# A change to a kernel

A Trainium2 kernel in raw Bass. Each change is traced through the code before it is run; then its result is given, and at the end why.

## The inputs

From the reference program:

~~~python
kernel_name = 'mk_macaron_d1_jaxref_r4_948a5a'
_drawn_inputs = setup_inputs
def setup_inputs(seed: int=0):
    np.random.seed(seed)
    _w = jnp.asarray
    def _L0_attn_setup():
        import jax, jax.numpy as jnp
        import numpy as np
        B, T, D, K = (4, 512, 512, 4)
        LN_EPS = 1e-05
        def _gated_scan(lam, z):
            b, t, d = z.shape
            k = lam.shape[0]
            a = jnp.broadcast_to(lam.astype(z.dtype), (b, t, d, k))
            zb = jnp.broadcast_to(z[..., None], (b, t, d, k))
            def combine(c1, c2):
                a1, b1 = c1
                a2, b2 = c2
                return (a1 * a2, b2 + a2 * b1)
            _, m = jax.lax.associative_scan(combine, (a, zb), axis=1)
            return m
        key = jax.random.key(seed)
        k_x, k_w = jax.random.split(key, 2)
        x = jax.random.normal(k_x, (B, T, D), dtype=jnp.float32)
        W = jax.random.normal(k_w, (D, D), dtype=jnp.float32) / np.sqrt(D)
        lam0 = jnp.asarray([0.999, 0.99, 0.9, 0.999], dtype=jnp.float32)
        lam_logit = jnp.log(lam0 / (1.0 - lam0))
        eta = jnp.asarray([1.0, 1.0, 1.0, 0.1], dtype=jnp.float32)
        gamma = jnp.ones((D,), dtype=jnp.float32)
        beta = jnp.zeros((D,), dtype=jnp.float32)
        return {'x': x, 'W': W, 'lam_logit': lam_logit, 'eta': eta, 'gamma': gamma, 'beta': beta}
    _L0_attn_in = _L0_attn_setup()
    def _L0_ffn_setup():
        import jax, jax.numpy as jnp
        import numpy as np
        DIM_IN = 512
        DIM_HIDDEN = 2048
        key = jax.random.key(seed)
        k_x, k_g, k_u, k_d = jax.random.split(key, 4)
        s_in = 1.0 / np.sqrt(DIM_IN)
        s_hid = 1.0 / np.sqrt(DIM_HIDDEN)
        x = jax.random.normal(k_x, (4, 512, DIM_IN), dtype=jnp.float32)
        w_gate = jax.random.uniform(k_g, (DIM_HIDDEN, DIM_IN), jnp.float32, -s_in, s_in)
        w_up = jax.random.uniform(k_u, (DIM_HIDDEN, DIM_IN), jnp.float32, -s_in, s_in)
        w_down = jax.random.uniform(k_d, (DIM_IN, DIM_HIDDEN), jnp.float32, -s_hid, s_hid)
        return {'x': x, 'w_gate': w_gate, 'w_up': w_up, 'w_down': w_down}
    _L0_ffn_in = _L0_ffn_setup()
    _d = {'L0_attn_x': _L0_attn_in['x'], 'L0_attn_W': _L0_attn_in['W'], 'L0_attn_lam_logit': _L0_attn_in['lam_logit'], 'L0_attn_eta': _L0_attn_in['eta'], 'L0_attn_gamma': _L0_attn_in['gamma'], 'L0_attn_beta': _L0_attn_in['beta'], 'L0_ffn_w_gate': _L0_ffn_in['w_gate'], 'L0_ffn_w_up': _L0_ffn_in['w_up'], 'L0_ffn_w_down': _L0_ffn_in['w_down']}
    _x0 = _d['L0_attn_x']
    _d['L0_attn_x'] = jax.random.normal(jax.random.fold_in(jax.random.key(seed), 1), (4, 512, 512), dtype=_x0.dtype)
    del _x0
    return _d
def setup_inputs(seed=0):
    import zlib
    import numpy as np
    out = dict(_drawn_inputs(seed))
    spreads = {'L0_attn_gamma': (1.0, 0.2), 'L0_attn_beta': (0.0, 0.1)}
    factors = {}
    for name, (base, spread) in spreads.items():
        noise = np.random.default_rng([zlib.crc32(name.encode()), seed]).standard_normal(out[name].shape)
        drawn = base * np.exp(spread * noise) if base else spread * noise
        out[name] = jnp.asarray(drawn.astype(out[name].dtype))
    for name, factor in factors.items():
        out[name] = (out[name] * factor).astype(out[name].dtype)
    return out
~~~

## The kernel

This version passes the check below. Parts that the changes do not touch are left out, as marked.

~~~python
from contextlib import ExitStack
import concourse.bass as bass
from concourse import mybir
F32 = mybir.dt.float32
F32R = mybir.dt.float32r
ALU = mybir.AluOpType
ACT = mybir.ActivationFunctionType
P = 128
EPS = 1e-5
S2, A11, S3, A12, S1, A22, S4 = range(7)
B11, B21, T2, T3, T1, T4, B22 = range(7)
def macaron_kernel(nc, x_in, w_ffn_in, w_scan_in, lam_logit_in, eta_in, gamma_in, beta_in, out):
    tiles, tokens, D = x_in.shape
    HT = w_ffn_in.shape[0]
    K = lam_logit_in.shape[0]
    DT = D // P
    ST = tokens // P
    W = DT * P
# ... lines 19 to 23 left out
    assert tokens == 512 and D == 512 and DT == ST == 4 and HT == 16 and tiles == 4 and K == 4
    with ExitStack() as ctx:
        def sb(name, shape, dt=F32):
            return ctx.enter_context(nc.sbuf_tensor(name, shape, dt))
        def sem(name):
            return ctx.enter_context(nc.semaphore(name))
        xt = sb("xt", [P, 7, 2, 2, tokens], F32R)
        zx = sb("zx", [P, 2, DT, tokens], F32R)
        hid1 = sb("hid1", [P, HT, tokens])
        hid0 = sb("hid0", [P, 2, 2, tokens], F32R)
# ... lines 34 to 39 stand in the diff
        gb = sb("gb", [P, 2, D])
        zw = sb("zw", [P, 2, W], F32R)
        ident = sb("ident", [P, P])
        lam = sb("lam", [P, K])
        lam_tmp = sb("lam_tmp", [P, 2, K])
        eta = sb("eta", [P, K])
# ... lines 46 to 55 left out
        post_mv = sb("post_mv", [P, 2, 2])
        post_ve = sb("post_ve", [P, 2])
        post_rstd = sb("post_rstd", [P, 2])
        gamma, beta = gb[:, 0, :], gb[:, 1, :]
        dn_raw = gb
        stage = [h_t[:, :, :].rearrange("p j (a n) -> p (j a) n", a=2),
                 x_tok[:, 12:16, :].rearrange("p j (a n) -> p (j a) n", a=2),
                 x_tok[:, 8:12, :].rearrange("p j (a n) -> p (j a) n", a=2)]
# ... lines 64 to 67 left out
        def made(k):
            return k - 1
        def upto(g):
            return g - 1
# ... lines 72 to 77 stand in the diff
        ps_d = [bank(f"ps_d{q}") for q in range(ST)]
        aux = bank("aux")
        d1_ps = [ps_a, ps_b, ps_c, aux]
        first_turn_ps = [ps_d[0], ps_d[1], ps_d[2], ps_d[3], ps_a, ps_b, ps_d[2], ps_d[3]]
        def by_tile(ps):
            return ps[:, :].rearrange("p (c n) -> p c n", c=DT)
# ... lines 84 to 90 left out
            return first_turn_ps[r] if k == 0 else ps_d[r % 4]
# ... lines 92 to 98 stand in the diff
            return hid1[:, 13 + si, :] if si < 2 else tmp[:, 4, :]
# ... lines 100 to 132 left out
        eta_arrived = sem("eta_arrived")
# ... lines 134 to 138 left out
        zw_stored = sem("zw_stored")
        items_stored = [sem(f"items_stored{u}") for u in range(2)]
        gua_loaded = [sem(f"gua_loaded{u}") for u in range(2)]
# ... lines 142 to 147 stand in the diff
        sums_ready = sem("sums_ready")
# ... lines 149 to 156 left out
        d_done = sem("d_done")
# ... lines 158 to 164 stand in the diff
        row_shifted = sem("row_shifted")
# ... lines 166 to 168 left out
        silu11, silu12, silu21, silu22 = sem("silu11"), sem("silu12"), sem("silu21"), sem("silu22")
# ... lines 170 to 175 stand in the diff
        dn_hi = sem("dn_hi")
# ... lines 177 to 182 left out
        zlo_ready = sem("zlo_ready")
        xlo_ready = sem("xlo_ready")
        gua_lo, gub_lo = sem("gua_lo"), sem("gub_lo")
# ... lines 186 to 191 left out
        row_x_ready = sem("row_x_ready")
        shift_ready = sem("shift_ready")
        raw_lo = sem("raw_lo")
        first_lo = sem("first_lo")
# ... lines 196 to 203 stand in the diff
            if n > 0:
                eng.wait_ge(semaphore, n)
# ... lines 206 to 209 left out
        def _(sp):
            x_v = x_in.rearrange("b (s p) d -> b p s d", p=P)
            out_v = out.rearrange("b (s p) d -> b p s d", p=P)
            def load_x_unit(r):
                sp.dma_start(x_tok[:, r, :], x_v[r // ST, :, r % ST, :]).then_inc(x_unit[r], 16)
            def load_stage(k):
# ... lines 216 to 222 left out
                elif k > 4:
                    last = 16 if k == 17 else k - 2
                    sp.wait_ge(gua_lo, made(last))
                    sp.wait_ge(gub_lo, made(last))
# ... lines 227 to 247 left out
            def keep_item(k, item):
                if item < 4:
                    sp.wait_ge(gua_lo, made(k))
                else:
                    sp.wait_ge(gub_lo, made(k))
# ... lines 253 to 257 left out
            def keep_zw(j):
                sp.wait_ge(zw_lo, j + 1)
                sp.dma_start(zw_kept[j], zw[:, :, :].bitcast(F32)).then_inc(zw_stored, 16)
# ... lines 261 to 268 left out
            def fetch_dn(n):
                if n >= 32 * PH:
# ... lines 271 to 281 stand in the diff
                sp.dma_start(out_v[b], x_tok[:, b * ST:(b + 1) * ST, :]).then_inc(out_stored, 16)
# ... lines 283 to 319 left out
            sp.dma_start(x_tok[:, 12:16, :], x_v[3]).then_inc(x_late[1], 16)
# ... lines 321 to 327 left out
            for n in range(18, 35):
# ... lines 329 to 333 left out
                if n == 29:
                    sp.dma_start(gamma, gamma_in.rearrange("(o d) -> o d", o=1).to_broadcast([P, D])
# ... lines 336 to 353 stand in the diff
                        for fetch in (fetch_a, fetch_b):
# ... lines 355 to 362 left out
                    if g + 2 < SETS * PH:
# ... lines 364 to 369 stand in the diff
                if p == 2:
                    sp.wait_ge(y1_added, 4 * p + 4)
                    store_tile(1)
            for q in range(ST):
                sp.wait_ge(y1_added, 4 * (PH - 1) + q + 1)
                sp.dma_start(out_v[3, :, q, :], x_tok[:, 3 * ST + q, :]).then_inc(out_stored, 16)
            sp.wait_ge(out_stored, 16 * 13)
        @block.scalar
        def _(act):
            def copy_p1(g):
# ... lines 380 to 389 left out
                act.copy(p1s(si), chain_bank(si)[:, :]).then_inc(p1_copied, 1)
# ... lines 391 to 455 left out
            def raw_hi_even(u):
                act.wait_ge(even_arrived[u], 16)
                act.copy(gu[:, u, A11:A12 + 1:2, 0, :], stage[u][:, 2:6:2, :]).then_inc(raw_hi, 1)
            def raw_hi_odd(u):
                act.wait_ge(odd_arrived[u], 16)
                act.copy(a21_part(u, 0), stage[u][:, 0, :]).then_inc(raw_hi, 1)
                act.copy(gu[:, u, A22, 0, :], stage[u][:, 6, :]).then_inc(raw_hi, 1)
# ... lines 463 to 466 left out
            def first_silu(name):
                act.wait_ge(plain_done, {"11": 1, "21": 2, "12": 5, "22": 6}[name])
                ps = {"11": ps_a, "21": ps_b, "12": ps_c, "22": aux}[name]
                done = {"11": silu11, "21": silu21, "12": silu12, "22": silu22}[name]
                act.activation(first_sg(name), ps[:, :], ACT.Silu).then_inc(done, 1)
            def dn_hi_of(h):
                act.wait_ge(dn_raw_arrived[h % 2], 16 * (h // 2 + 1))
                wait(act, d_done, h - 2)
                wait(act, dn_stored[h % 3], 16 * (h // 3))
                act.copy(dn[:, h % 3, 0, :], dn_raw[:, h % 2, :]).then_inc(dn_hi, 1)
            def zw_hi_of(j):
# ... lines 478 to 491 stand in the diff
                    act.wait_ge(first_lo, r + 1)
                l, s = r // 4, r % 4
                act.copy(tmp[:, 4 * l:4 * l + 4, s * P:(s + 1) * P], by_tile(turn_bank(k, r))
                         ).then_inc(placed_x, 1)
            def hi_first(r):
                act.wait_ge(turned_x, r + 1)
                act.copy(first_part(r, 0), turn_bank(0, r)[:, :].rearrange("p (o k n) -> p o k n", o=2, k=2)
                         ).then_inc(first_hi, 1)
            def hi_x(k, op):
# ... lines 501 to 508 left out
                act.copy(xt[:, op, 0, :, :], x_raw[op]).then_inc(xhi_ready, 1)
            def d1_hi(p, m):
                wait(act, d_done, 32 * p + 16 + m - 4 + 1 if m >= 4 else 32 * p)
# ... lines 512 to 517 left out
            x_v = x_in.rearrange("b (s p) d -> b p s d", p=P)
# ... lines 519 to 556 left out
            def first_quad(p):
                g, u = SETS * p, SETS * p + 1
                beside = p in (1, 2)
                copy_p1(g)
# ... lines 561 to 579 stand in the diff
            for p in range(PH):
                beside = p in (1, 2)
                if p > 0:
                    first_quad(p)
                for si in range(2, SETS):
# ... lines 585 to 589 left out
                    if up:
# ... lines 591 to 599 stand in the diff
                        silu_of(g, "11")
# ... lines 601 to 606 left out
                    if p == 0:
# ... lines 608 to 615 stand in the diff
                d1_hi(p, 1)
# ... lines 617 to 641 left out
        def _(pool):
# ... lines 643 to 660 left out
            def rstd_post(p, s):
                pool.wait_ge(post_ve_done, 8 * (p - 1) + s + 1)
                pool.tensor_tensor(post_rstd[:, s % 2:s % 2 + 1], post_ve[:, s % 2:s % 2 + 1],
                                   minus_half[:, 0:1], ALU.pow).then_inc(post_rstd_done, 1)
            def add_beta(p, v):
                pool.wait_ge(beta_arrived, 16)
                pool.wait_ge(row_z_ready, 8 * (p - 1) + v + 1)
                x = x_tok[:, 8 * ((p - 1) % 2) + v, :]
                pool.tensor_tensor(x, x, beta, ALU.add).then_inc(xb_done, 1)
            pool.memset(ident[:, :], 0.0).then_inc(const_set, 1)
# ... lines 671 to 685 left out
            sums(17)
# ... lines 687 to 703 stand in the diff
        @block.vector
        def _(dve):
            def c11(g):
# ... lines 707 to 710 left out
                dve.tensor_tensor(dst, p1s(si), p2_bank(si)[:, :], ALU.add).then_inc(c11_done, 1)
            def c22(g):
# ... lines 713 to 716 left out
                dve.tensor_tensor(dst, u3s(si), p5_bank(si)[:, :], ALU.add).then_inc(c22_done, 1)
            def c12(g):
# ... lines 719 to 722 left out
                dve.tensor_tensor(dst, u2s(si), p5_bank(si)[:, :], ALU.add).then_inc(c12_done, 1)
# ... lines 724 to 729 left out
            def gated22(g):
                p, q = g // SETS, g % SETS // 2
                dve.wait_ge(c22_done, upto(g))
                dve.wait_ge(silu22, 8 * p + q + 1)
                dve.tensor_tensor(hid1[:, 2 * q + 1, :], u3s(g % SETS), sg("22"), ALU.mult).then_inc(hid1_done, 1)
# ... lines 735 to 739 left out
            def gated21(g):
                p, q = g // SETS, g % SETS // 2
                dve.wait_ge(silu21, 8 * p + q + 1)
                dve.wait_ge(p4_done, upto(g))
                dve.tensor_tensor(sg("21"), sg("21"), chain_bank(g % SETS)[:, :], ALU.mult
                                  ).then_inc(hid21_done, 1)
# ... lines 746 to 784 left out
            def dn_lo_of(h):
                dve.wait_ge(dn_hi, h + 1)
                dve.tensor_tensor(dn[:, h % 3, 1, :], dn_raw[:, h % 2, :], dn[:, h % 3, 0, :].bitcast(F32),
                                  ALU.subtract).then_inc(dn_lo, 1)
# ... lines 789 to 792 left out
            def stats_x(k, c):
                t0 = 8 * (k % 2)
                for r in (2 * c, 2 * c + 1):
                    if k == 0:
                        dve.wait_ge(x_unit[r], 16)
                    if k == 1:
                        dve.wait_ge(x_late[r // 4], 16)
                    dve.bn_stats(lnx_st[:, r, :], x_tok[:, t0 + r, :])
                dve.drain()
                for r in (2 * c, 2 * c + 1):
                    dve.bn_aggr(lnx_mv[:, r, :], lnx_st[:, r, :]).then_inc(lnx_mv_done, 1)
                dve.wait_ge(lnx_mv_done, 8 * k + 2 * c + 2)
                dve.tensor_scalar(lnx_ve[:, 2 * c:2 * c + 2], lnx_mv[:, 2 * c:2 * c + 2, 1], EPS, None, ALU.add
                                  ).then_inc(lnx_ve_done, 1)
            def norm_x(k, r):
                dve.wait_ge(lnx_rstd_done, 4 * k + r // 2 + 1)
# ... lines 809 to 815 stand in the diff
                dve.wait_ge(first_hi, r + 1)
                dve.tensor_tensor(first_part(r, 1), turn_bank(0, r)[:, :].rearrange("p (o k n) -> p o k n", o=2, k=2),
                                  first_part(r, 0).bitcast(F32), ALU.subtract).then_inc(first_lo, 1)
            def lo_x(k, op):
                dve.wait_ge(xhi_ready, parts(k, op))
                dve.tensor_tensor(xt[:, op, 1, :, :], x_raw[op], xt[:, op, 0, :, :].bitcast(F32), ALU.subtract
                                  ).then_inc(xlo_ready, 1)
            def t_of(k, op):
                if op == T1:
                    dve.wait_ge(placed_x, 8 * k + 8)
                    dve.tensor_tensor(x_raw[T1], b12, x_raw[B11], ALU.subtract).then_inc(t_step, 1)
                if op == T2:
                    dve.wait_ge(t_step, 4 * k + 1)
                    dve.tensor_tensor(x_raw[T2], x_raw[B22], x_raw[T1], ALU.subtract).then_inc(t_step, 1)
                if op == T3:
                    dve.tensor_tensor(x_raw[T3], x_raw[B22], b12, ALU.subtract).then_inc(t_step, 1)
                if op == T4:
                    dve.wait_ge(t_step, 4 * k + 2)
                    dve.tensor_tensor(x_raw[T4], x_raw[B21], x_raw[T2], ALU.subtract).then_inc(t_step, 1)
            def stats_z(p, c):
                t0 = 8 * ((p - 1) % 2)
                for v in (2 * c, 2 * c + 1):
                    if v >= 4:
                        dve.wait_ge(y1_added, 4 * p)
                    else:
                        dve.wait_ge(y0_added, 4 * p)
                    dve.bn_stats(lnx_st[:, v, :], x_tok[:, t0 + v, :])
                dve.drain()
                for v in (2 * c, 2 * c + 1):
                    dve.bn_aggr(lnz_mv[:, v, :], lnx_st[:, v, :]).then_inc(lnz_mv_done, 1)
                dve.wait_ge(lnz_mv_done, 8 * (p - 1) + 2 * c + 2)
                dve.tensor_scalar(lnz_ve[:, 2 * c:2 * c + 2], lnz_mv[:, 2 * c:2 * c + 2, 1], EPS, None, ALU.add
# ... lines 848 to 900 stand in the diff
                dve.wait_ge(post_mv_done, n + 1)
                dve.tensor_scalar(post_ve[:, u:u + 1], post_mv[:, u, 1:2], EPS, None, ALU.add
# ... lines 903 to 910 stand in the diff
                u = s % 2
                x = x_tok[:, 8 * ((p - 1) % 2) + s, :]
# ... lines 913 to 919 stand in the diff
                dve.tensor_tensor(zx[:, 1, m % 4, :], hid1[:, m, :], zx[:, 0, m % 4, :].bitcast(F32),
# ... lines 921 to 926 stand in the diff
                if q < ST - 1:
# ... lines 928 to 964 stand in the diff
                    dn_lo_of(si)
# ... lines 966 to 981 stand in the diff
                c11(g)
                if beside:
                    norm_z(p, 0)
# ... lines 985 to 1005 stand in the diff
                gated12(u)
            def one_set(p, si):
# ... lines 1008 to 1015 left out
                if up:
                    lo0(g, 0)
                    gated22(g)
                    gated21(g)
# ... lines 1020 to 1024 left out
            def window(p):
                k = p + 1
# ... lines 1027 to 1033 stand in the diff
                    stats_x(k, 3)
                d1_lo(p, 2)
                for m in range(16):
                    if m == 0:
                        for q in range(ST):
# ... lines 1039 to 1117 left out
        def _(pe):
            def three(dst, a_hi, a_lo, b_hi, b_lo, start, stop, chained=False):
                pe.matmul(dst, a_hi, b_hi, start=start, stop=False, skip_group_check=chained)
                pe.matmul(dst, a_hi, b_lo, start=False, stop=False, skip_group_check=chained)
                return pe.matmul(dst, a_lo, b_hi, start=False, stop=stop, skip_group_check=chained)
            def six(dst, g, item, op, start):
                for k in range(2):
                    a = slice(k * P, (k + 1) * P)
                    last = three(dst[:, :], gu[:, g % 2, item, 0, a], gu[:, g % 2, item, 1, a],
# ... lines 1127 to 1220 left out
            def down0_end(p, h):
                if h == 0:
                    if p == 0:
                        pe.wait_ge(hid1_done, 2)
# ... lines 1225 to 1231 stand in the diff
                n = 32 * p + 16 + m
# ... lines 1233 to 1235 left out
                for q in range(ST):
                    if m == 0:
# ... lines 1238 to 1243 left out
                        if q == 3 and p in (1, 2):
                            pe.wait_ge(h_free, 8 * p)
                    a = slice(q * P, (q + 1) * P)
                    last = three(d1_ps[q][:, :], zx[:, 0, m % 4, a], zx[:, 1, m % 4, a], dn[:, s, 0, :],
                                 dn[:, s, 1, :], m == 0, m == HT - 1)
                    if m == HT - 1 and q < ST - 1:
                        last.then_inc(d1_last, 1)
                last.then_inc(d_done, 1)
# ... lines 1252 to 1254 left out
            def plain_part(dst, u, row, col, w_part, x_part, c=slice(0, tokens)):
                for j in range(2):
# ... lines 1257 to 1259 left out
                    for k in range(2):
                        last = pe.matmul(dst[:, c], w[:, k * P:(k + 1) * P], x[:, k, c],
# ... lines 1262 to 1264 left out
            def plain_first():
# ... lines 1266 to 1273 left out
                for h, c in enumerate(halves):
                    pe.wait_ge(first_lo, 2 * h + 2)
                    last = plain_part(ps_a, 0, 0, 0, 0, 1, c)
# ... lines 1277 to 1287 left out
            def turn_x(k, r):
                if k == 0 and r >= 4:
                    pe.wait_ge(row_shifted, r - 3)
                else:
                    pe.wait_ge(row_x_ready, 8 * k + r + 1 - (4 if k else 0))
# ... lines 1293 to 1303 left out
                for c in range(DT):
                    last = pe.transpose(ps[:, c * P:(c + 1) * P], row[:, c * P:(c + 1) * P], ident[:, :])
                last.then_inc(turned_x, 1)
            def turn_z(p, v):
                n = 8 * (p - 1)
                pe.wait_ge(row_z_ready, n + v + 1)
                if v == 0:
                    pe.wait_ge(y1_added, 4 * p)
# ... lines 1312 to 1376 stand in the diff
                turn_x(0, r)
# ... lines 1378 to 1402 left out
            def first_quad(p):
                g, u = SETS * p, SETS * p + 1
                beside = p in (1, 2)
# ... lines 1406 to 1421 left out
                if beside:
                    turn_z(p, 3)
# ... lines 1424 to 1427 left out
            for p in range(PH):
                if p > 0:
                    first_quad(p)
                for si in range(2, SETS):
# ... lines 1432 to 1444 stand in the diff
                    down0_begin(p, h)
# ... lines 1446 to 1480 left out
~~~

## The check

Each version is built for the chip and then run in the instruction-level simulator with its race detector on. The run must end, and the outputs must be finite and agree with the reference within bounds. A version can fail by a data race, a semaphore race, a deadlock, NaN or inf, wrong values, a read of memory that it has not written, or a refusal by the build. The simulator fills memory that was never written with NaN and refuses most reads of bytes that still belong to an earlier tile.

## Change 1, to the kernel above

~~~diff
--- before.py
+++ after.py
@@ -34,6 +34,8 @@
         tmp = sb("tmp", [P, 8, tokens])
         gu = sb("gu", [P, 2, 7, 2, HALF], F32R)
         dn = sb("dn", [P, 3, 2, D], F32R)
+        with nc.sbuf_tensor("zw_rows", [P, tiles * ST, D], F32R) as zw_rows:
+            pass
         x_tok = sb("x_tok", [P, tiles * ST, D])
         h_t = sb("h_t", [P, DT, tokens])
         rows = sb("rows", [P, 2, D])
@@ -72,6 +74,7 @@
         gu_kept = nc.dram_tensor("gu_kept", [SETS, P, 7, 2, HALF], F32).ap()
         dn_kept = nc.dram_tensor("dn_kept", [HT, P, 2, D], F32).ap()
         zw_kept = nc.dram_tensor("zw_kept", [DT, P, 2, W], F32).ap()
+        x_kept = nc.dram_tensor("x_kept", [2 * ST, P, D], F32).ap()
         def bank(name):
             return ctx.enter_context(nc.psum_tensor(name, [P, 512], F32))
         ps_a, ps_b, ps_c = bank("ps_a"), bank("ps_b"), bank("ps_c")
@@ -92,7 +95,14 @@
         def turn_z_bank(v):
             return ps_d[3] if v in (1, 3) else aux
         def row_z(v):
-            return rows[:, 1 if v in (1, 3, 5) else 0, :]
+            return zw[:, v % 2, :].bitcast(F32)
+        scan_sum = zw[:, 0, :].bitcast(F32)
+        post_row = zw[:, 1, :].bitcast(F32)
+        def group_rows(p):
+            return 8 * (p % 2)
+        def zw_chunk(p, k, part):
+            r = group_rows(p) + 4 * part
+            return zw_rows[:, r:r + 4, k * P:(k + 1) * P]
         def sg(name):
             return tmp[:, {"11": 0, "12": 1, "21": 2, "22": 3}[name], :]
         def p1s(si):
@@ -142,6 +152,8 @@
         gub_loaded = [sem(f"gub_loaded{u}") for u in range(2)]
         dn_loaded = [sem(f"dn_loaded{u}") for u in range(3)]
         zw_loaded = sem("zw_loaded")
+        x_stored = sem("x_stored")
+        x_back = [sem(f"x_back{b}") for b in range(2)]
         out_stored = sem("out_stored")
         const_set = sem("const_set")
         ident_ready = sem("ident_ready")
@@ -158,7 +170,6 @@
         d1_last = sem("d1_last")
         turned_x = sem("turned_x")
         turned_z = sem("turned_z")
-        turned_h = sem("turned_h")
         z_done = sem("z_done")
         exp_done = sem("exp_done")
         silu_loaded = sem("silu_loaded")
@@ -170,6 +181,7 @@
         hi0_ready = sem("hi0_ready")
         d1hi_ready = sem("d1hi_ready")
         zhi_ready = sem("zhi_ready")
+        placed_z = sem("placed_z")
         placed_x = sem("placed_x")
         xhi_ready = sem("xhi_ready")
         gua_hi, gub_hi = sem("gua_hi"), sem("gub_hi")
@@ -196,8 +208,7 @@
         row_z_ready = sem("row_z_ready")
         t_step = sem("t_step")
         scan_step = sem("scan_step")
-        z_free = sem("z_free")
-        sum_done = sem("sum_done")
+        total_done = sem("total_done")
         h_free = sem("h_free")
         post_done = sem("post_done")
         def wait(eng, semaphore, n):
@@ -271,11 +282,23 @@
                     return
                 sp.wait_ge(d_done, n - 2)
                 sp.dma_start(dn[:, n % 3, :, :].bitcast(F32), dn_kept[n % HT]).then_inc(dn_loaded[n % 3], 16)
-            def fetch_zw(i):
-                if i >= 16:
-                    return
-                wait(sp, z_done, i)
-                sp.dma_start(zw[:, :, :].bitcast(F32), zw_kept[i % DT]).then_inc(zw_loaded, 16)
+            def fetch_zw(p, j):
+                if j == 0 and p == 1:
+                    sp.wait_ge(zw_stored, 16 * DT)
+                if j == 0:
+                    sp.wait_ge(row_x_ready, 8 * p + 4)
+                    if p == 2:
+                        sp.wait_ge(x_stored, 16 * 8)
+                r = group_rows(p) + j
+                sp.dma_start(zw_rows[:, r:r + 5:4, :].bitcast(F32), zw_kept[j]).then_inc(zw_loaded, 16)
+            def keep_x(s):
+                sp.wait_ge(post_done, s + 1)
+                sp.dma_start(x_kept[s], x_tok[:, s, :]).then_inc(x_stored, 16)
+            def load_back(p, b):
+                sp.wait_ge(z_done, 8 * p)
+                r = group_rows(p) + 4 * b
+                rows_from = x_v[2 + b] if p == 1 else x_kept[4 * b:4 * b + 4].rearrange("s p d -> p s d")
+                sp.dma_start(x_tok[:, r:r + 4, :], rows_from).then_inc(x_back[b], 16)
             def store_unit(b, q):
                 sp.dma_start(out_v[b, :, q, :], x_tok[:, b * ST + q, :]).then_inc(out_stored, 16)
             def store_tile(b):
@@ -336,18 +359,18 @@
                                  ).then_inc(gamma_arrived, 16)
                     sp.dma_start(beta, beta_in.rearrange("(o d) -> o d", o=1).to_broadcast([P, D])
                                  ).then_inc(beta_arrived, 16)
-                if n == 31:
-                    sp.wait_ge(zw_stored, 16 * DT)
-                    fetch_zw(0)
             for item in range(7):
                 keep_item(17, item)
             for p in range(1, PH):
                 for si in range(SETS):
                     g = SETS * p + si
                     beside = p in (1, 2)
-                    z = si - 2 if 2 <= si < 6 else si - 6 if 10 <= si < 14 else None
-                    if beside and z is not None:
-                        fetch_zw(8 * (p - 1) + z + 1)
+                    if beside and 3 <= si < 7:
+                        fetch_zw(p, si - 3)
+                    if p == 1 and 10 <= si < 14:
+                        keep_x(si - 10)
+                    if beside and si == 15:
+                        load_back(p, 0)
                     if si == 0:
                         continue
                     if si == 1:
@@ -364,6 +387,10 @@
                         fetch_b(g + 2)
                 for n in range(32 * p + 14, 32 * p + 32):
                     fetch_dn(n + 3)
+                    if p == 1 and 14 <= n - 32 * p < 18:
+                        keep_x(n - 32 * p - 10)
+                    if p in (1, 2) and n == 32 * p + 19:
+                        load_back(p, 1)
                     if p >= 2 and n - 32 * p in (20, 22, 24, 26):
                         sp.wait_ge(y0_added, 4 * p + 4)
                         store_unit(2 * (p - 2), (n - 32 * p - 20) // 2)
@@ -478,14 +505,22 @@
                 act.wait_ge(zw_raw_arrived[j % 2], 16 * (j // 2 + 1))
                 wait(act, zw_stored, 16 * j)
                 act.copy(zw[:, 0, :], rows[:, j % 2, :]).then_inc(zw_hi, 1)
-            def hi_z(p, v):
-                if v == 0:
+            def place_z(p, v):
+                n = 8 * (p - 1)
+                if p == 1 and v == 0:
+                    act.wait_ge(gub_lo, made(17))
+                wait(act, zlo_ready, n if v < 4 else n + 4)
+                act.wait_ge(turned_z, n + v + 1)
+                s = v % 4
+                act.copy(h_t[:, :, s * P:(s + 1) * P], by_tile(turn_z_bank(v))).then_inc(placed_z, 1)
+            def hi_total(p, j):
+                n = 8 * (p - 1)
+                if j == 0:
                     act.wait_ge(d_done, 32 * p)
-                if v == 4:
-                    act.wait_ge(z_done, 8 * (p - 1) + 4)
-                act.wait_ge(turned_z, 8 * (p - 1) + v + 1)
-                s = v % 4
-                act.copy(zx[:, 0, :, s * P:(s + 1) * P], by_tile(turn_z_bank(v))).then_inc(zhi_ready, 1)
+                if j == 4:
+                    act.wait_ge(z_done, n + 4)
+                act.wait_ge(total_done, n + j + 1)
+                act.copy(zx[:, 0, j % 4, :], h_t[:, j % 4, :]).then_inc(zhi_ready, 1)
             def place_x(k, r):
                 act.wait_ge(turned_x, 8 * k + r + 1)
                 if k == 0:
@@ -561,19 +596,19 @@
                 silu_of(g, "11")
                 copy_p1(u)
                 if beside:
-                    hi_z(p, 0)
+                    place_z(p, 0)
                 copy_u2(g)
                 copy_u2(u)
                 if beside:
-                    hi_z(p, 1)
+                    place_z(p, 1)
                 copy_u3(g)
                 copy_u3(u)
                 hi0(u, 0)
                 if beside:
-                    hi_z(p, 2)
+                    place_z(p, 2)
                 silu_of(g, "22")
                 if beside:
-                    hi_z(p, 3)
+                    place_z(p, 3)
                 silu_of(g, "21")
                 hi0(u, 1)
                 silu_of(g, "12")
@@ -591,9 +626,11 @@
                         silu_of(g - 1, "12")
                     elif si > 2:
                         hi0(g - 1, 1)
+                    if beside and si == 7:
+                        place_z(p, 4)
                     copy_u2(g)
-                    if beside and si == 6:
-                        hi_z(p, 4)
+                    if beside and si == 7:
+                        place_z(p, 5)
                     if up:
                         hi0(g, 0)
                     else:
@@ -608,8 +645,16 @@
                         dn_hi_of(si)
                         if 5 <= si < 9:
                             zw_hi_of(si - 5)
-                    if beside and 6 <= si < 9:
-                        hi_z(p, si - 1)
+                    if beside and si == 7:
+                        place_z(p, 6)
+                        place_z(p, 7)
+                    if beside and si in (2, 4, 5, 6):
+                        hi_total(p, (2, 4, 5, 6).index(si))
+                    if beside and si == 11:
+                        for j in (4, 5, 6):
+                            hi_total(p, j)
+                    if beside and si == 12:
+                        hi_total(p, 7)
                 g = SETS * p + SETS - 1
                 d1_hi(p, 0)
                 hi0(g, 1)
@@ -687,17 +732,14 @@
             for p in (1, 2):
                 for c in range(4):
                     rstd_z(p, c)
-                for v in range(6):
+                for v in range(8):
                     add_beta(p, v)
-                rstd_post(p, 0)
-                add_beta(p, 6)
-                rstd_post(p, 1)
-                add_beta(p, 7)
-                rstd_post(p, 2)
-                rstd_post(p, 3)
+                for s in range(4):
+                    rstd_post(p, s)
                 rstd_x(p + 1, 0)
+                rstd_post(p, 4)
                 rstd_x(p + 1, 1)
-                for s in range(4, 8):
+                for s in range(5, 8):
                     rstd_post(p, s)
                 rstd_x(p + 1, 2)
                 rstd_x(p + 1, 3)
@@ -809,7 +851,7 @@
                 if k > 0:
                     dve.wait_ge(turned_x, 8 * k + r - 1)
                 if r < 2 and k in (2, 3):
-                    dve.wait_ge(turned_z, 8 * (k - 1))
+                    dve.wait_ge(total_done, 8 * (k - 1))
                 dve.tensor_scalar(row_x(k, r), x_tok[:, 8 * (k % 2) + r, :], lnx_mv[:, r, 0:1],
                                   lnx_rstd[:, r:r + 1], ALU.subtract, ALU.mult).then_inc(row_x_ready, 1)
             def lo_first(r):
@@ -848,53 +890,52 @@
                                   ).then_inc(lnz_ve_done, 1)
             def norm_z(p, v):
                 dve.wait_ge(lnz_rstd_done, 4 * (p - 1) + v // 2 + 1)
-                if v < 2:
-                    dve.wait_ge(turned_x, 8 * p + 8)
-                elif v < 4 or v == 6:
-                    dve.wait_ge(turned_z, 8 * (p - 1) + v - 1)
-                elif v == 7:
-                    dve.wait_ge(turned_z, 8 * (p - 1) + v)
+                n = 8 * (p - 1)
+                if v < 2 and p == 1:
+                    dve.wait_ge(zw_stored, 16 * DT)
+                elif v < 2:
+                    dve.wait_ge(post_done, n)
+                else:
+                    dve.wait_ge(turned_z, n + v - 1)
+                if v == 4:
+                    dve.wait_ge(total_done, n + 4)
                 dve.tensor_scalar(row_z(v), x_tok[:, 8 * ((p - 1) % 2) + v, :], lnz_mv[:, v, 0:1],
                                   lnz_rstd[:, v:v + 1], ALU.subtract, ALU.mult).then_inc(row_z_ready, 1)
-            def lo_z(p, v):
-                dve.wait_ge(zhi_ready, 8 * (p - 1) + v + 1)
-                s = slice(v % 4 * P, (v % 4 + 1) * P)
-                dve.tensor_tensor(zx[:, 1, :, s], by_tile(turn_z_bank(v)), zx[:, 0, :, s].bitcast(F32),
+            def lo_total(p, j):
+                dve.wait_ge(zhi_ready, 8 * (p - 1) + j + 1)
+                dve.tensor_tensor(zx[:, 1, j % 4, :], h_t[:, j % 4, :], zx[:, 0, j % 4, :].bitcast(F32),
                                   ALU.subtract).then_inc(zlo_ready, 1)
-            def scan_m(i, k):
+            def scan_m(j, k):
                 return dve.tensor_tensor_scan(rows[:, k % 2, :], lam[:, k:k + 1].to_broadcast([P, tokens]),
-                                              aux[:, :], 0.0, ALU.mult, ALU.add)
-            def scan_add(i, k, to):
-                return dve.scalar_tensor_tensor(h_t[:, i % 4, :], rows[:, k % 2, :], eta[:, k:k + 1], to,
-                                                ALU.mult, ALU.add)
+                                              h_t[:, j % 4, :], 0.0, ALU.mult, ALU.add)
+            def scan_add(k, to, total):
+                return dve.scalar_tensor_tensor(total, rows[:, k % 2, :], eta[:, k:k + 1], to, ALU.mult, ALU.add)
             def scan_begin(p, j):
-                i = 8 * (p - 1) + j
-                dve.wait_ge(eta_arrived, 16)
-                dve.wait_ge(turned_z, 8 * (p - 1) + (4 if j < 4 else 8))
-                dve.wait_ge(z_done, i + 1)
-                if j == 4:
-                    dve.wait_ge(post_done, 8 * (p - 1) + 4)
-                scan_m(i, 0).then_inc(scan_step, 1)
-                scan_m(i, 1).then_inc(scan_step, 1)
-                wait(dve, turned_h, 8 * (p - 1) if j < 4 else 8 * (p - 1) + 4)
-                dve.wait_ge(scan_step, 6 * i + 1)
-                scan_add(i, 0, aux[:, :]).then_inc(scan_step, 1)
-                dve.wait_ge(scan_step, 6 * i + 3)
-                scan_m(i, 2).then_inc(scan_step, 1)
+                n, i = 8 * (p - 1), 8 * (p - 1) + j
+                if j == 0:
+                    dve.wait_ge(eta_arrived, 16)
+                    dve.wait_ge(turned_x, 8 * p + 8)
+                dve.wait_ge(placed_z, n + (4 if j < 4 else 8))
+                dve.wait_ge(turned_z, n + (4 if j < 4 else 8))
+                wait(dve, total_done, i)
+                scan_m(j, 0).then_inc(scan_step, 1)
+                scan_m(j, 1).then_inc(scan_step, 1)
+                dve.wait_ge(scan_step, 7 * i + 1)
+                scan_add(0, h_t[:, j % 4, :], scan_sum).then_inc(scan_step, 1)
+                dve.wait_ge(scan_step, 7 * i + 3)
+                scan_m(j, 2).then_inc(scan_step, 1)
             def scan_end(p, j):
                 i = 8 * (p - 1) + j
-                total = h_t[:, i % 4, :]
-                scan_add(i, 1, total).then_inc(scan_step, 1)
-                dve.wait_ge(scan_step, 6 * i + 5)
-                scan_m(i, 3).then_inc(z_free, 1)
-                scan_add(i, 2, total).then_inc(scan_step, 1)
-                dve.wait_ge(z_free, i + 1)
-                dve.wait_ge(scan_step, 6 * i + 6)
-                scan_add(i, 3, total).then_inc(sum_done, 1)
+                scan_add(1, scan_sum, scan_sum).then_inc(scan_step, 1)
+                dve.wait_ge(scan_step, 7 * i + 5)
+                scan_m(j, 3).then_inc(scan_step, 1)
+                scan_add(2, scan_sum, scan_sum).then_inc(scan_step, 1)
+                dve.wait_ge(scan_step, 7 * i + 7)
+                scan_add(3, scan_sum, h_t[:, j % 4, :]).then_inc(total_done, 1)
             def post_begin(p, s):
                 n = 8 * (p - 1) + s
                 u = s % 2
-                dve.wait_ge(turned_h, n + 1)
+                dve.wait_ge(z_done, n + 1)
                 dve.bn_stats(post_st[:, :], aux[:, :])
                 dve.drain()
                 dve.bn_aggr(post_mv[:, u, :], post_st[:, :]).then_inc(post_mv_done, 1)
@@ -903,8 +944,10 @@
                                   ).then_inc(post_ve_done, 1)
                 dve.wait_ge(gamma_arrived, 16)
                 if s == 0:
-                    dve.wait_ge(turned_z, 8 * (p - 1) + 6)
-                dve.scalar_tensor_tensor(rows[:, 1, :], aux[:, :], post_mv[:, u, 0:1], gamma, ALU.subtract,
+                    dve.wait_ge(turned_z, n + 8)
+                else:
+                    dve.wait_ge(post_done, n)
+                dve.scalar_tensor_tensor(post_row, aux[:, :], post_mv[:, u, 0:1], gamma, ALU.subtract,
                                          ALU.mult).then_inc(h_free, 1)
             def post_end(p, s):
                 n = 8 * (p - 1) + s
@@ -913,7 +956,7 @@
                 dve.wait_ge(h_free, n + 1)
                 dve.wait_ge(xb_done, n + 1)
                 dve.wait_ge(post_rstd_done, n + 1)
-                dve.scalar_tensor_tensor(x, rows[:, 1, :], post_rstd[:, u:u + 1], x, ALU.mult, ALU.add
+                dve.scalar_tensor_tensor(x, post_row, post_rstd[:, u:u + 1], x, ALU.mult, ALU.add
                                          ).then_inc(post_done, 1)
             def d1_lo(p, m):
                 dve.wait_ge(d1hi_ready, 16 * p + m + 1)
@@ -921,6 +964,8 @@
                                   ALU.subtract).then_inc(d1lo_ready, 1)
             def add_y0(p, q):
                 dve.wait_ge(d_done, 32 * p + 16)
+                if p in (1, 2):
+                    dve.wait_ge(x_back[0], 16 * p)
                 x = x_tok[:, 8 * (p % 2) + q, :]
                 dve.scalar_tensor_tensor(x, ps_d[q][:, :], 0.5, x, ALU.mult, ALU.add).then_inc(y0_added, 1)
             def add_y1(p, q):
@@ -928,37 +973,47 @@
                     dve.wait_ge(d1_last, 3 * p + q + 1)
                 else:
                     dve.wait_ge(d_done, 32 * p + 32)
+                if p in (1, 2):
+                    dve.wait_ge(x_back[1], 16 * p)
                 x = x_tok[:, 8 * (p % 2) + 4 + q, :]
                 dve.scalar_tensor_tensor(x, d1_ps[q][:, :], 0.5, x, ALU.mult, ALU.add).then_inc(y1_added, 1)
             def before_c11(p, si):
                 if p in (1, 2):
-                    if si == 2:
-                        stats_z(p, 2)
-                        stats_z(p, 3)
-                    if si in (10, 15):
-                        post_end(p, 3 if si == 10 else 5)
-                    if si in (11, 12):
+                    if si in (5, 6, 7):
+                        lo_total(p, si - 4)
+                    if 9 <= si < 13:
+                        post_end(p, si - 9)
+                    if si == 12:
+                        lo_total(p, 4)
+                        lo_total(p, 5)
+                    if si == 13:
+                        lo_total(p, 7)
+                    if si in (13, 14):
                         dve.wait_ge(post_done, 8 * (p - 1) + 4)
-                        stats_x(p + 1, si - 11)
+                        stats_x(p + 1, si - 13)
+                    if si == 14:
+                        post_end(p, 4)
+                    if si == 15:
+                        post_end(p, 6)
                 if p == 0 and si in (9, 10):
                     stats_x(1, si - 9)
             def after_c11(p, si):
                 if p == 0:
                     gu_lo_a(si + 1)
                 if p in (1, 2):
-                    if 2 <= si < 6:
-                        scan_begin(p, si - 2)
-                    if 10 <= si < 14:
-                        scan_begin(p, si - 6)
-                    if si == 6:
-                        lo_z(p, 4)
-                        norm_z(p, 5)
-                    if 7 <= si < 10 or si >= 14:
-                        s = si - 7 if si < 10 else 2 * (si - 14) + 4
-                        post_begin(p, s)
-                        if si in (7, 8):
-                            norm_z(p, si - 1)
-                        post_end(p, s)
+                    if si in (2, 3, 6):
+                        scan_begin(p, {2: 0, 3: 1, 6: 3}[si])
+                    if si in (4, 5):
+                        scan_end(p, si - 3)
+                    if si == 7:
+                        norm_z(p, 6)
+                        norm_z(p, 7)
+                    if si in (8, 9, 12):
+                        scan_begin(p, {8: 4, 9: 5, 12: 7}[si])
+                    if si in (10, 11):
+                        scan_end(p, si - 5)
+                    if si in (14, 15):
+                        post_begin(p, {14: 5, 15: 7}[si])
             def before_c12(p, si):
                 if p == 0:
                     gu_lo_b(si + 1)
@@ -966,16 +1021,28 @@
                     if 5 <= si < 9:
                         zw_lo_of(si - 5)
                 if p in (1, 2):
-                    if 2 <= si < 6:
-                        scan_end(p, si - 2)
-                    if 10 <= si < 14:
-                        scan_end(p, si - 6)
-                    if si == 5:
+                    if si == 3:
+                        lo_total(p, 0)
+                    if si == 4:
+                        scan_begin(p, 2)
+                    if 8 <= si < 12:
+                        post_begin(p, si - 8)
+                    if si == 10:
+                        scan_begin(p, 6)
+                    if si in (2, 6, 8, 12):
+                        scan_end(p, {2: 0, 6: 3, 8: 4, 12: 7}[si])
+                    if si == 6:
                         norm_z(p, 4)
-                    if 6 <= si < 9:
-                        lo_z(p, si - 1)
-                    if si in (9, 14, 15):
-                        post_begin(p, {9: 3, 14: 5, 15: 7}[si])
+                        norm_z(p, 5)
+                    if si == 12:
+                        lo_total(p, 6)
+                    if si == 13:
+                        post_begin(p, 4)
+                    if si == 14:
+                        post_end(p, 5)
+                        post_begin(p, 6)
+                    if si == 15:
+                        post_end(p, 7)
             def first_quad(p):
                 beside = p in (1, 2)
                 g, u = SETS * p, SETS * p + 1
@@ -985,21 +1052,19 @@
                     norm_z(p, 1)
                 c11(u)
                 if beside:
-                    lo_z(p, 0)
                     norm_z(p, 2)
                 gated11(u)
                 if beside:
-                    lo_z(p, 1)
                     norm_z(p, 3)
                 c22(g)
                 c22(u)
+                if beside:
+                    stats_z(p, 2)
                 lo0(u, 0)
+                gated22(u)
+                gated21(u)
                 if beside:
-                    lo_z(p, 2)
-                gated22(u)
-                if beside:
-                    lo_z(p, 3)
-                gated21(u)
+                    stats_z(p, 3)
                 c12(g)
                 lo0(u, 1)
                 c12(u)
@@ -1027,7 +1092,6 @@
                 d1_lo(p, 0)
                 d1_lo(p, 1)
                 if p in (1, 2):
-                    post_end(p, 7)
                     dve.wait_ge(post_done, 8 * p)
                 if p < PH - 1:
                     stats_x(k, 2)
@@ -1225,7 +1289,7 @@
                     else:
                         pe.wait_ge(c12_done, upto(16 * p + 1))
                     if p in (1, 2):
-                        pe.wait_ge(zlo_ready, 8 * (p - 1) + 4)
+                        pe.wait_ge(placed_z, 8 * (p - 1) + 4)
                 down0(p, h, 2)
                 down0(p, h, 3).then_inc(d_done, 1)
             def down1(p, m):
@@ -1312,65 +1376,37 @@
                 if v == 1:
                     pe.wait_ge(placed_x, 8 * p + 8)
                 if v in (2, 3):
-                    pe.wait_ge(zlo_ready, n + v - 1)
-                if v == 4:
-                    pe.wait_ge(z_free, n + 4)
-                if v == 5:
-                    pe.wait_ge(zlo_ready, n + 5)
-                if v in (6, 7):
-                    pe.wait_ge(h_free, n + v - 5)
+                    pe.wait_ge(placed_z, n + v - 1)
+                if v >= 4:
+                    pe.wait_ge(placed_z, n + v)
                 ps, row = turn_z_bank(v), row_z(v)
                 for c in range(DT):
                     last = pe.transpose(ps[:, c * P:(c + 1) * P], row[:, c * P:(c + 1) * P], ident[:, :])
                 last.then_inc(turned_z, 1)
-            def turn_h(p, s):
+            def mix(p, s):
                 n = 8 * (p - 1)
-                pe.wait_ge(sum_done, n + (4 if s < 4 else 8))
-                if s in (0, 1, 2):
-                    pe.wait_ge(zlo_ready, n + 6 + s)
-                elif s == 4:
-                    pe.wait_ge(z_free, n + 8)
+                pe.wait_ge(zw_loaded, 64 * p)
+                pe.wait_ge(zlo_ready, n + (4 if s < 4 else 8))
+                if s == 0:
+                    pe.wait_ge(placed_z, n + 8)
                 else:
                     pe.wait_ge(h_free, n + s)
                 a = slice(s % 4 * P, (s % 4 + 1) * P)
-                for j in range(DT):
-                    last = pe.transpose(aux[:, j * P:(j + 1) * P], h_t[:, j, a], ident[:, :])
-                last.then_inc(turned_h, 1)
-            def mix(p, i):
-                n = 8 * (p - 1)
-                pe.wait_ge(zw_loaded, 16 * (n + i + 1))
-                if i == 0:
-                    pe.wait_ge(zlo_ready, n + 4)
-                elif i == 4:
-                    pe.wait_ge(zlo_ready, n + 8)
-                    pe.wait_ge(h_free, n + 4)
-                else:
-                    pe.wait_ge(z_free, n + i)
                 for k in range(DT):
-                    a = slice(k * P, (k + 1) * P)
-                    last = three(aux[:, :], zw[:, 0, a], zw[:, 1, a], zx[:, 0, k, :], zx[:, 1, k, :], k == 0,
-                                 k == DT - 1)
+                    last = three(by_tile(aux), zx[:, 0, k, a], zx[:, 1, k, a], zw_chunk(p, k, 0),
+                                 zw_chunk(p, k, 1), k == 0, k == DT - 1)
                 last.then_inc(z_done, 1)
-            def after_p2(p, si):
+            def beside_set(p, si, after):
                 if p not in (1, 2):
                     return
-                if 2 <= si < 6:
-                    mix(p, si - 2)
-                if si == 6:
-                    turn_z(p, 4)
-                if 7 <= si < 10:
-                    turn_h(p, si - 7)
-                if 10 <= si < 14:
-                    mix(p, si - 6)
-                if si >= 14:
-                    turn_h(p, 2 * (si - 14) + 4)
-            def after_p4(p, si):
-                if p not in (1, 2):
-                    return
-                if 6 <= si < 9:
-                    turn_z(p, si - 1)
-                if si in (9, 14, 15):
-                    turn_h(p, {9: 3, 14: 5, 15: 7}[si])
+                if si == 7:
+                    turn_z(p, {"p2": 4, "p6": 5, "p5": 6, "p4": 7}[after])
+                if after == "p2" and 8 <= si < 12:
+                    mix(p, si - 8)
+                if after == "p2" and si in (14, 15):
+                    mix(p, {14: 5, 15: 7}[si])
+                if after == "p4" and si in (13, 14):
+                    mix(p, {13: 4, 14: 6}[si])
             pe.wait_ge(ident_ready, 1)
             keep_warm(WARM)
             for r in range(4):
@@ -1432,13 +1468,15 @@
                     g = SETS * p + si
                     prod1(g)
                     prod2(g)
-                    after_p2(p, si)
+                    beside_set(p, si, "p2")
                     prod6(g)
                     down0_begin(p, si - 2)
+                    beside_set(p, si, "p6")
                     prod7(g)
                     prod5(g)
+                    beside_set(p, si, "p5")
                     prod4(g)
-                    after_p4(p, si)
+                    beside_set(p, si, "p4")
                     down0_end(p, si - 2)
                     prod3(g)
                 for h in (14, 15):
~~~

### Trace

1. Hunks in order.
- `zw_rows` [P,16,512] F32R is opened and closed just before `x_tok` [P,16,512].
- `x_kept` is added in DRAM.
- `row_z`, `scan_sum` and `post_row` move into `zw`; `zw_chunk` slices `zw_rows`.
- Semaphores: `x_stored`, `x_back[2]`, `placed_z`, `total_done` in; `turned_h`, `z_free`, `sum_done` out.
- SP: `fetch_zw(p, j)`, `keep_x`, `load_back`.
- ACT: `place_z` (bank to `h_t`), `hi_total` (`h_t` to `zx`).
- Pool: order of `add_beta`, `rstd_post`, `rstd_x`.
- DVE: scan runs on `h_t` before the mix; new slots for many of the helper calls.
- PE: `mix` writes token-major output into `aux`; `turn_h` is gone; turns 4 to 7 sit in set 7.

2. Does the algebra survive scanning first? `lam` and `eta` are [P, K], shared by all channels, so a scan along tokens commutes with the feature mix. Old: `zw[:, 0, a]` stationary for output tile j. New: stationary `zx[:, 0, k, a]` (features k, 128 tokens), moving `zw_rows[:, r:r+4, k*P:(k+1)*P]`, shape [128,4,128], into `by_tile(aux)` [128,4,128]. Column j*128+m is output feature m of tile j, which is what `turn_h` used to produce. `fetch_zw` puts part 0 in row r and part 1 in r+4, as `zw_chunk` reads them. Output is 512 fp32, one bank. Values agree.

3. Is the alias with `x_tok` destructive? Both tensors are 32 KiB a partition, and the name is closed before `x_tok` opens, so they share bytes. At p=1 rows 8–15 are overwritten. Their readers are stats and `norm_x` for k=1. `row_x_ready` counts 4 for k=0 (`turn_x` subtracts 4), so 8*1+4 = 12 means all eight rows. At p=2 rows 0–7: 20, plus `x_stored` 128, which is eight full DMAs. Closed.

4. Are the rows restored? p=1: group 1 still holds original x before `add_y0`, and `x_v[2 + b]` reloads rows 8–11 and 12–15. p=2: `x_kept` holds the post results; `keep_x(s)` waits `post_done` s+1. `load_back` waits `z_done` 8p, and `add_y0`/`add_y1` wait `x_back[b]` 16p. Each `x_back` has one DMA per phase. Closed.

5. `zw_loaded` 64p: four DMAs of 16 per phase, full totals only. `zw_kept` is read after `zw_stored` 64. Closed.

6. Reuse of `zw`. `norm_z` v=0,1: p=1 waits `zw_stored` 64; p=2 waits `post_done` 8, covering the last `post_row` read. v=2 waits `turned_z` n+1 (row 0 read), v=3 n+2. `scan_sum` is `zw[:, 0]`; `scan_begin` waits `turned_z` n+4. v=4 waits `total_done` n+4 before taking slot 0 back. Second half: `scan_begin(4)` waits `turned_z` n+8, and `post_begin(0)` waits n+8 before writing slot 1; later posts wait `post_done` n, the previous end. No overlap is left.

7. Scan counts. Per j: m0 1, m1 2, add0 3, m2 4, add1 5, m3 6, add2 7. add0 waits 7i+1; m2 waits 7i+3 (slot 0 read); m3 waits 7i+5; add3 waits 7i+7, so m3 has finished reading `h_t[:, j]` before it is overwritten. i=0 ends at 7; i=15 starts at 105. Calls on DVE run begin/end in pairs: 0 in set 2, 1 in 3–4, 2 in 4–5, 3 in 6, 4 in 8, 5 in 9–10, 6 in 10–11, 7 in 12. `rows` is free because j=0 waits `turned_x` 8p+8, and `norm_x` waits `total_done` 8(k-1). The same-engine hazard that the Trainium skill's VectorE page warns of is met with waits.

8. `h_t`. At p=1 `place_z(0)` waits `gub_lo` 16, the last stage-copy; the slot of stage 17 is in a left-out line. For v>=4 it waits `zlo_ready` n+4, all four first-half totals read; p=2 v<4 waits 8. The scan waits `placed_z` n+4 or n+8. `hi_total` waits `total_done`, and `z_done` n+4 at j=4 before `zx` is replaced. Holds.

9. Could set 7 lock up? PE: turn 4 (after p2) needs `placed_z` n+4 and row 4 from DVE set 6. ACT `place_z(4)` needs `zlo_ready` n+4, which is `lo_total(3)` before c11 of set 7, which needs `hi_total(3)` at ACT set 6's end, which needs `scan_end(3)` in DVE set 6. After c11, DVE `norm_z(6)` waits turn 4 and `norm_z(7)` waits turn 5. Turn 5 follows prod6 and `down0_begin(p, 5)`; prod6's own waits are left out, but `copy_p1` precedes `place_z(4)` on ACT, and row 5 was written in set 6. Then `copy_u2`, `place_z(5)`, turn 6 after prod5, turn 7 after prod4 with `place_z(6)` at ACT's set end. No printed cycle.

10. Mixes. s=0..3 in sets 8–11 after p2, DVE reads before c12. `mix(s)` waits `h_free` n+s; `post_begin(s)` waits `z_done` n+s+1. mix 4 set 13 p4; 5 set 14 p2, read after c11; 6 set 14 p4, read before c12 after `post_end(5)`; 7 set 15 p2, read after c11. Pool order rstd_x 0, post 4, rstd_x 1, post 5 matches DVE's stats in 13, begin 4 in 13, stats in 14, begin 5 in 14. SP's `load_back(p, 0)` in set 15 waits mix 7, whose weights were fetched in set 13. Advances.

11. Banks. `aux`: turn v to turn v+1 through `placed_z`; mix 0 waits `placed_z` n+8; down1 waits `h_free` 8p; p=2's turn 0 waits `y1_added` 8. `ps_d[3]`: turn 3 waits `placed_z` n+2, and down0 waits n+4 before q=3. Separated.

12. Does `d1_hi(p, 0)` overwrite `zx` under mix 7? Lines 512–517 are left out. PE issues mix 7 before prod6 of set 15, and the Trainium skill's TensorE page says matmuls complete in program order; ACT's `copy_u2` of that set consumes prod6, before `d1_hi`. Ordered.

13. Window: `post_end(p, 7)` moved to before c12 of set 15, and `post_done` 8p is still waited. `keep_x(4..7)` come at n=14..17, ahead of p=2's `fetch_zw`.

14. Weighing: no fault was found. The riskiest access is `zw_rows` over `x_tok`, closed by `sp.wait_ge(row_x_ready, 8 * p + 4)`, `x_stored` and `x_back`. What remains is the use of a closed tensor's name, and unseen waits. The forecast is a pass.

Verdict before the run: it passes the check (chance of passing: 76 in 100).

### Result

The version passed the check. It also gave the right result on a Trainium2 chip.

## Why change 1 passed

A near version deadlocked:

~~~text
DeadlockException: Deadlock detected!
simulate(): machine quiescent with 55 timeline(s) still parked — deadlock:
  core 0 I-1540: parked on SemWait { wait: SyncWait { sync_type: semaphore, id: 159, ant_name: Some("p6_done"), wait_mode: sem_ge_imm, wait_value: Some(25), wait_reg: None }, receive_overhead_ns: 8 }
  core 0 I-2617: parked on SemWait { wait: SyncWait { sync_type: semaphore, id: 211, ant_name: Some("post_ve_done"), wait_mode: sem_ge_imm, wait_value: Some(2), wait_reg: None }, receive_overhead_ns: 35 }
[cut]
~~~

From that version to this one:

~~~diff
--- before.py
+++ after.py
@@ -936,5 +936,5 @@
                 n = 8 * (p - 1) + s
                 u = s % 2
-                dve.wait_ge(z_done, n + s + 1)
+                dve.wait_ge(z_done, n + 1)
                 dve.bn_stats(post_st[:, :], aux[:, :])
                 dve.drain()
@@ -947,5 +947,5 @@
                     dve.wait_ge(turned_z, n + 8)
                 else:
-                    dve.wait_ge(post_done, n + s)
+                    dve.wait_ge(post_done, n)
                 dve.scalar_tensor_tensor(post_row, aux[:, :], post_mv[:, u, 0:1], gamma, ALU.subtract,
                                          ALU.mult).then_inc(h_free, 1)
~~~

It holds because `mix` and `post_begin` hand `aux` back and forth with counts that match. For s above 0, `mix(p, s)` waits `h_free` at its own n + s, where n is 8 * (p - 1). `post_begin` reads only after `dve.wait_ge(z_done, n + 1)`, where n already contains s.

At p=1, s=1 that asks for `z_done` 2, which mixes 0 and 1 supply. Its last read of `aux` then raises `h_free` to 2, and mix 2 may start.

The near version adds s twice. `post_begin(1, 1)` then asks for `z_done` 3, so it needs mix 2, while mix 2 needs `h_free` 2 from that same call. The message fits: `rstd_post(1, 1)` is the wait for `post_ve_done` 2, which that call never increments. The `p6_done` 25 wait is likely ACT's for g = 26, since `upto(26)` is 25; PE would stand at mix 2 in set 10, ahead of `prod6`.

The other differing line would stall too: `n + s` asks for `post_done` 2 at s=1, but only `post_end(1, 0)` has come before. That second stall was not reached in the run.

The deciding rule comes from the code: a wait may not need an increment that comes after itself in the dependency chain. Separately from the simulator, this version was right on the chip.

The trace in hindsight. Step 10 decided it: "`mix(s)` waits `h_free` n+s; `post_begin(s)` waits `z_done` n+s+1", with n taken as 8 * (p - 1), is the handshake that the near version breaks.

Step 10 also says "mix 7, whose weights were fetched in set 13". That is false: `if beside and 3 <= si < 7` fetches all four chunks in sets 3 to 6.

Step 8 left the slot of stage 17 open, step 9 the waits of `prod6`, and step 12 the body of `d1_hi`; step 12 also stated, unseen, what `copy_u2` consumes. Those lines are left out. The result settles them as far as the pass goes, along with the doubt about using the closed `zw_rows`.

To carry over. When a two-engine handshake over one PSUM bank is recounted, put numbers into both waits for the second trip, and check whether the local `n` already holds the loop index.
